# First version of a fused pre-norm decoder layer (windowed attention, retention cross-attention, shared FFN plus MoE) in raw Bass with hand-placed semaphores

A Trainium2 kernel in raw Bass, reviewed for correctness before it was run.

## The reference

~~~python
import numpy as np
import jax
import jax.numpy as jnp
def _softmax(x, axis=-1):
    return jax.nn.softmax(x, axis=axis)
def _gelu(x):
    return jax.nn.gelu(x, approximate=True)
def _silu(x):
    return jax.nn.silu(x)
def _sigmoid(x):
    return jax.nn.sigmoid(x)
def _layernorm(x, axis=-1, eps=1e-05):
    m = jnp.mean(x, axis=axis, keepdims=True)
    v = jnp.var(x, axis=axis, keepdims=True)
    return (x - m) / jnp.sqrt(v + eps)
def _scatter_add(tgt, idx, src, axis=0):
    return tgt.at[idx].add(src)
def _segment_sum(src, seg, n):
    return jax.ops.segment_sum(src, seg, n)
kernel_name = 'mk_decoder_preln_d1_seqx_r8_b1c0e4'
def setup_inputs(seed: int=0):
    np.random.seed(seed)
    _w = jnp.asarray
    def _rec_inputs():
        import jax
        import jax.numpy as jnp
        _rk = jax.random.key(seed)
        x = 7.22e-05 + 1 * jax.random.normal(jax.random.fold_in(_rk, 1), (16, 128, 256), jnp.float32)
        _lenS = 128 - jax.random.randint(jax.random.fold_in(_rk, 7), (16,), 0, max(1, 128 // 4) + 1, jnp.int32)
        _lenS2 = 128 - jax.random.randint(jax.random.fold_in(_rk, 8), (16,), 0, max(1, 128 // 4) + 1, jnp.int32)
        _ctx_2048P = jax.random.normal(jax.random.fold_in(_rk, 11), (16, 16, 256), jnp.float32)
        _ctx_2048c = jax.random.dirichlet(jax.random.fold_in(_rk, 511), 0.3 * jnp.ones((16,), jnp.float32), (16, 128))
        _ctx_2048t = jnp.einsum('bsk,bkd->bsd', _ctx_2048c, _ctx_2048P)
        _ctx_2048t = _ctx_2048t * jax.lax.rsqrt(jnp.mean(jnp.square(_ctx_2048t)) + 1e-12) * 0.953939
        ctx_2048 = 4.13588e-05 + 0.999923 * (_ctx_2048t + 0.3 * jax.random.normal(jax.random.fold_in(_rk, 611), (16, 128, 256), jnp.float32))
        return (x, ctx_2048)
    x, ctx_2048 = _rec_inputs()
    def _L0_attn_setup():
        import jax, jax.numpy as jnp
        import numpy as np
        D_MODEL = 256
        N_HEADS = 16
        D_HEAD = D_MODEL // N_HEADS
        WINDOW = 64
        SCALE = D_HEAD ** (-0.5)
        key = jax.random.key(seed)
        ks = jax.random.split(key, 5)
        B, S = (2, 512)
        x = jax.random.normal(ks[0], (B, S, D_MODEL), dtype=jnp.float32)
        W_qkv = jax.random.normal(ks[1], (D_MODEL, 3 * D_MODEL), dtype=jnp.float32) * D_MODEL ** (-0.5)
        b_qkv = jax.random.normal(ks[2], (3 * D_MODEL,), dtype=jnp.float32) * 0.02
        W_out = jax.random.normal(ks[3], (D_MODEL, D_MODEL), dtype=jnp.float32) * D_MODEL ** (-0.5)
        b_out = jax.random.normal(ks[4], (D_MODEL,), dtype=jnp.float32) * 0.02
        return {'x': x, 'W_qkv': W_qkv, 'b_qkv': b_qkv, 'W_out': W_out, 'b_out': b_out}
    _L0_attn_all = _L0_attn_setup()
    _L0_attn_in = {k: v for k, v in _L0_attn_all.items() if k in ('W_qkv', 'b_qkv', 'W_out', 'b_out')}
    del _L0_attn_all
    def _L0_xattn_setup():
        import jax, jax.numpy as jnp
        import numpy as np
        B, S, DIM, HD = (4, 128, 256, 128)
        H = DIM // HD
        GN_EPS = 0.001
        def _decay_masks(n_heads, seq_len):
            gam = 1.0 - 2.0 ** (-5.0 - jnp.arange(n_heads, dtype=jnp.float32))
            idx = jnp.arange(seq_len, dtype=jnp.float32)
            expo = idx[None, :] - idx[:, None]
            D = jnp.where(expo[None, :, :] <= 0, gam[:, None, None] ** expo[None, :, :], 0.0)
            return D / jnp.sqrt(D.sum(axis=-1))[:, None, :]
        key = jax.random.key(seed)
        ks = jax.random.split(key, 8)
        x = jax.random.normal(ks[0], (B, S, DIM), dtype=jnp.float32)
        k = jax.random.normal(ks[1], (B, S, DIM), dtype=jnp.float32)
        v = jax.random.normal(ks[2], (B, S, DIM), dtype=jnp.float32)
        Wh = jax.random.normal(ks[3], (H, HD, HD), dtype=jnp.float32) / np.sqrt(HD)
        wg_w = jax.random.normal(ks[4], (DIM, DIM), dtype=jnp.float32) / np.sqrt(DIM)
        wo_w = jax.random.normal(ks[5], (DIM, DIM), dtype=jnp.float32) / np.sqrt(DIM)
        gn_gamma = jnp.ones((DIM,), dtype=jnp.float32)
        gn_beta = jnp.zeros((DIM,), dtype=jnp.float32)
        return {'x': x, 'k': k, 'v': v, 'Wh': Wh, 'wg_w': wg_w, 'wo_w': wo_w, 'gn_gamma': gn_gamma, 'gn_beta': gn_beta}
    _L0_xattn_all = _L0_xattn_setup()
    _L0_xattn_in = {k: v for k, v in _L0_xattn_all.items() if k in ('Wh', 'wg_w', 'wo_w', 'gn_gamma', 'gn_beta')}
    del _L0_xattn_all
    def _L0_ffn_setup():
        import jax, jax.numpy as jnp
        import numpy as np
        DIM = 256
        N_EXPERTS = 8
        TOP_K = 2
        key = jax.random.key(seed)
        ks = jax.random.split(key, 5)
        x = jax.random.normal(ks[0], (4, 512, DIM), dtype=jnp.float32)
        W_up = jax.random.normal(ks[1], (DIM, DIM), dtype=jnp.float32) * (1.0 / np.sqrt(DIM))
        W_down = jax.random.normal(ks[2], (DIM, DIM), dtype=jnp.float32) * (1.0 / np.sqrt(DIM))
        W_gate = jax.random.normal(ks[3], (N_EXPERTS, DIM), dtype=jnp.float32) * (1.0 / np.sqrt(DIM))
        W_expert = jax.random.normal(ks[4], (DIM, DIM), dtype=jnp.float32) * (1.0 / np.sqrt(DIM))
        return {'x': x, 'W_up': W_up, 'W_down': W_down, 'W_gate': W_gate, 'W_expert': W_expert}
    _L0_ffn_all = _L0_ffn_setup()
    _L0_ffn_in = {k: v for k, v in _L0_ffn_all.items() if k in ('W_up', 'W_down', 'W_gate', 'W_expert')}
    del _L0_ffn_all
    return {'x': x, 'ctx_2048': ctx_2048, 'L0_attn_W_qkv': _L0_attn_in['W_qkv'], 'L0_attn_b_qkv': _L0_attn_in['b_qkv'], 'L0_attn_W_out': _L0_attn_in['W_out'], 'L0_attn_b_out': _L0_attn_in['b_out'], 'L0_xattn_Wh': _L0_xattn_in['Wh'], 'L0_xattn_wg_w': _L0_xattn_in['wg_w'], 'L0_xattn_wo_w': _L0_xattn_in['wo_w'], 'L0_xattn_gn_gamma': _L0_xattn_in['gn_gamma'], 'L0_xattn_gn_beta': _L0_xattn_in['gn_beta'], 'L0_ffn_W_up': _L0_ffn_in['W_up'], 'L0_ffn_W_down': _L0_ffn_in['W_down'], 'L0_ffn_W_gate': _L0_ffn_in['W_gate'], 'L0_ffn_W_expert': _L0_ffn_in['W_expert']}
def reference(x, ctx_2048, L0_attn_W_qkv, L0_attn_b_qkv, L0_attn_W_out, L0_attn_b_out, L0_xattn_Wh, L0_xattn_wg_w, L0_xattn_wo_w, L0_xattn_gn_gamma, L0_xattn_gn_beta, L0_ffn_W_up, L0_ffn_W_down, L0_ffn_W_gate, L0_ffn_W_expert):
    import jax
    import jax.numpy as jnp
    def _L0_attn_ref(x, W_qkv, b_qkv, W_out, b_out):
        import jax, jax.numpy as jnp
        import numpy as np
        D_MODEL = 256
        N_HEADS = 16
        D_HEAD = D_MODEL // N_HEADS
        WINDOW = 64
        SCALE = D_HEAD ** (-0.5)
        B, S, D = x.shape
        nb = S // WINDOW
        qkv = x @ W_qkv + b_qkv
        q, k, v = jnp.split(qkv, 3, axis=-1)
        def to_blocks(t):
            return t.reshape(B, nb, WINDOW, N_HEADS, D_HEAD).transpose(0, 3, 1, 2, 4)
        q, k, v = (to_blocks(q), to_blocks(k), to_blocks(v))
        scores = jnp.einsum('bhnqd,bhnkd->bhnqk', q, k) * SCALE
        causal = jnp.tril(jnp.ones((WINDOW, WINDOW), dtype=bool))
        scores = jnp.where(causal, scores, -jnp.inf)
        attn = jax.nn.softmax(scores, axis=-1)
        out = jnp.einsum('bhnqk,bhnkd->bhnqd', attn, v)
        out = out.transpose(0, 2, 3, 1, 4).reshape(B, S, D)
        return out @ W_out + b_out
    def _L0_xattn_ref(x, k, v, Wh, wg_w, wo_w, gn_gamma, gn_beta):
        import jax, jax.numpy as jnp
        import numpy as np
        B, S, DIM, HD = (4, 128, 256, 128)
        H = DIM // HD
        GN_EPS = 0.001
        def _decay_masks(n_heads, seq_len):
            gam = 1.0 - 2.0 ** (-5.0 - jnp.arange(n_heads, dtype=jnp.float32))
            idx = jnp.arange(seq_len, dtype=jnp.float32)
            expo = idx[None, :] - idx[:, None]
            D = jnp.where(expo[None, :, :] <= 0, gam[:, None, None] ** expo[None, :, :], 0.0)
            return D / jnp.sqrt(D.sum(axis=-1))[:, None, :]
        b, s, dim = x.shape
        h, hd, _ = Wh.shape
        xh = x.reshape(b, s, h, hd)
        kh = k.reshape(b, s, h, hd)
        vh = v.reshape(b, s, h, hd)
        Q = jnp.einsum('bshd,hde->bshe', xh, Wh)
        K = jnp.einsum('bshd,hde->bshe', kh, Wh)
        V = jnp.einsum('bshd,hde->bshe', vh, Wh)
        scores = jnp.einsum('bshe,bthe->bhst', Q, K) / jnp.sqrt(jnp.float32(hd))
        Dn = _decay_masks(h, s)
        masked = scores * Dn[None, :, :, :]
        A = jnp.maximum(jnp.abs(masked.sum(axis=0)), 1.0)
        O = jnp.einsum('hst,bthe->bshe', A, V).reshape(b, s, dim)
        mu = O.mean(axis=-1, keepdims=True)
        var = O.var(axis=-1, keepdims=True)
        Y = (O - mu) / jnp.sqrt(var + GN_EPS) * gn_gamma + gn_beta
        W = jax.nn.relu(x @ wg_w)
        return W * Y @ wo_w
    def _L0_ffn_ref(x, W_up, W_down, W_gate, W_expert):
        import jax, jax.numpy as jnp
        import numpy as np
        DIM = 256
        N_EXPERTS = 8
        TOP_K = 2
        logits = jnp.einsum('bsd,ed->bse', x, W_gate)
        routing_weights, selected_experts = jax.lax.top_k(logits, TOP_K)
        shared_out = jnp.einsum('bsd,od->bso', jax.nn.relu(jnp.einsum('bsd,od->bso', x, W_up)), W_down)
        rw = jax.nn.softmax(routing_weights, axis=-1)
        expert_out = jnp.einsum('bsd,do->bso', x, W_expert)
        moe_out = jnp.sum(rw, axis=-1, keepdims=True) * expert_out
        return shared_out + moe_out
    x = x + _L0_attn_ref(_layernorm(x, axis=-1), L0_attn_W_qkv, L0_attn_b_qkv, L0_attn_W_out, L0_attn_b_out)
    x = x + _L0_xattn_ref(_layernorm(x, axis=-1), ctx_2048, ctx_2048, L0_xattn_Wh, L0_xattn_wg_w, L0_xattn_wo_w, L0_xattn_gn_gamma, L0_xattn_gn_beta)
    x = x + _L0_ffn_ref(_layernorm(x, axis=-1), L0_ffn_W_up, L0_ffn_W_down, L0_ffn_W_gate, L0_ffn_W_expert)
    return x
_drawn_inputs = setup_inputs
def setup_inputs(seed=0):
    import zlib
    import numpy as np
    out = dict(_drawn_inputs(seed))
    spreads = {'L0_xattn_gn_gamma': (1.0, 0.2), 'L0_xattn_gn_beta': (0.0, 0.1)}
    factors = {'L0_attn_b_out': 3.044, 'L0_ffn_W_gate': 8.0}
    for name, (base, spread) in spreads.items():
        noise = np.random.default_rng([zlib.crc32(name.encode()), seed]).standard_normal(out[name].shape)
        drawn = base * np.exp(spread * noise) if base else spread * noise
        out[name] = jnp.asarray(drawn.astype(out[name].dtype))
    for name, factor in factors.items():
        out[name] = (out[name] * factor).astype(out[name].dtype)
    return out
~~~

## The kernel

A first version; none has passed the check yet.

The kernel runs the whole decoder layer on one core with activations resident in SBUF, handling the 16 sequences as eight chunks of two. The first pass pipelines windowed attention for chunk i with the cross-attention projections of chunk i-1, and accumulates the batch-summed retention scores in one PSUM bank. The second pass applies the shared retention matrix, group norm, gate and FFN. Scores, probabilities and transposed probabilities are double buffered, and all ordering between engines is by counting semaphores.

~~~python
from contextlib import ExitStack
import concourse.bass as bass
from concourse import mybir
ALU = mybir.AluOpType
ACT = mybir.ActivationFunctionType
F32 = mybir.dt.float32
BF16 = mybir.dt.bfloat16
AX_X = mybir.AxisListType.X
P = 128
LN_EPS = 1e-5
GN_EPS = 1e-3
WINDOW = 64
HEADS = 16
DH = 16
ATT_SCALE = float(DH) ** -0.5
def kernel_body(nc, x, ctx_in, w_qkv, b_qk, b_v, w_out, b_out, wh, wg, wo, gamma, beta,
                              w_up, w_down, w_gate, w_expert, ident_in, mask_sel_in, mask_in, decay_in, out):
    B, S, D = x.shape
    KT = D // P
    TPC = 2
    NC = B // TPC
    TOK = TPC * P
    NW = S // WINDOW
    HPH = HEADS // KT
    PAIRS = HEADS // 2
    VW = DH + 1
    E = w_gate.shape[0]
    assert S == P and D == 2 * P and NW == 2
    with ExitStack() as ctx:
        def sb(name, shape, dt=F32):
            return ctx.enter_context(nc.sbuf_tensor(name, shape, dt))
        def pb(name):
            return ctx.enter_context(nc.psum_tensor(name, [P, 512], F32))
        def sem(name):
            return ctx.enter_context(nc.semaphore(name))
        x_all = sb("x_all", [P, NC, TPC * D])
        v_all = sb("v_all", [P, KT, NC, TOK])
        wT_all = sb("wT_all", [P, KT, NC, TOK])
        wqkv_sb = sb("wqkv_sb", [P, KT, 3 * D])
        wout_sb = sb("wout_sb", [P, KT, D])
        wh_sb = sb("wh_sb", [P, KT, P])
        whT_sb = sb("whT_sb", [P, KT, P])
        gram_sb = sb("gram_sb", [P, KT, P])
        wg_sb = sb("wg_sb", [P, KT, D])
        wo_sb = sb("wo_sb", [P, KT, D])
        wup_sb = sb("wup_sb", [P, KT, D])
        wdn_sb = sb("wdn_sb", [P, KT, D])
        wgate_sb = sb("wgate_sb", [E, D])
        wupT_sb = sb("wupT_sb", [P, KT, D])
        wdnT_sb = sb("wdnT_sb", [P, KT, D])
        wex_sb = sb("wex_sb", [P, KT, D + E])
        bqk_sb = sb("bqk_sb", [P, 2 * KT])
        bv_sb = sb("bv_sb", [P, D])
        bout_sb = sb("bout_sb", [P, D])
        gb_sb = sb("gb_sb", [P, 2 * KT])
        ident = sb("ident", [P, P])
        mask_sel = sb("mask_sel", [P, P], BF16)
        mask = sb("mask", [P, WINDOW], BF16)
        decay = sb("decay", [P, KT, P])
        zeros = sb("zeros", [P, 2 * P], BF16)
        minus_half = sb("minus_half", [P, TPC])
        hn = sb("hn", [P, TPC, D])
        ctx_sb = sb("ctx_sb", [P, TPC, D])
        hT = sb("hT", [P, KT, TOK])
        kT = sb("kT", [P, KT, TOK])
        qT = sb("qT", [P, KT, TOK])
        k_heads = sb("k_heads", [P, KT, HPH, TOK])
        v_pairs = sb("v_pairs", [P, TPC, NW, PAIRS, 2, VW])
        probs = [sb(f"probs{n}", [P, HPH, WINDOW]) for n in range(2)]
        probsT = [sb(f"probsT{n}", [P, 512]) for n in range(2)]
        rowmax = sb("rowmax", [P, 2, HPH])
        rsum = sb("rsum", [P, TPC, HEADS])
        att = sb("att", [P, TPC, D])
        attT = sb("attT", [P, KT, TOK])
        x1n = sb("x1n", [P, TPC, D])
        x1nT = sb("x1nT", [P, KT, TOK])
        qpT = sb("qpT", [P, KT, TOK])
        ctxT = sb("ctxT", [P, KT, TOK])
        bn1, bn2, bn3, bn4 = (sb(f"bn{n}", [P, TPC, 6]) for n in range(1, 5))
        mv1, mv2, mv3, mv4 = (sb(f"mv{n}", [P, TPC, 2]) for n in range(1, 5))
        ve1, ve2, ve3, ve4 = (sb(f"ve{n}", [P, TPC]) for n in range(1, 5))
        rs1, rs2, rs3, rs4 = (sb(f"rs{n}", [P, TPC]) for n in range(1, 5))
        dec = sb("dec", [P, KT * P])
        dabs = sb("dabs", [P, KT * P])
        aT = sb("aT", [P, KT, P])
        on = sb("on", [P, TPC, D])
        yT = sb("yT", [P, KT, TOK])
        zT = sb("zT", [P, KT, TOK])
        x2n = sb("x2n", [P, TPC, D])
        x2nT = sb("x2nT", [P, KT, TOK])
        uT = sb("uT", [P, KT, TOK])
        top = sb("top", [P, TPC, 8])
        ldiff = sb("ldiff", [P, TPC])
        esec = sb("esec", [P, TPC])
        eden = sb("eden", [P, TPC])
        einv = sb("einv", [P, TPC])
        rw = sb("rw", [P, TPC])
        s_bank = [pb("s_bank0"), pb("s_bank1")]
        t_bank = [pb("t_bank0"), pb("t_bank1")]
        o_bank = pb("o_bank")
        g_bank = [pb("g_bank0"), pb("g_bank1")]
        c_bank = pb("c_bank")
        ld_x0, ld_x, ld_ctx, ld_wqkv, ld_const, ld_w = map(
            sem, "ld_x0 ld_x ld_ctx ld_wqkv ld_const ld_w".split())
        pool_const = sem("pool_const")
        turned, turned_out = sem("turned"), sem("turned_out")
        hT_ps, k_ps, q_ps, v_ps, attT_ps, y_ps = map(sem, "hT_ps k_ps q_ps v_ps attT_ps y_ps".split())
        x1nT_ps, w_ps, qp_ps, ctxT_ps, vx_ps, sc_ps = map(sem, "x1nT_ps w_ps qp_ps ctxT_ps vx_ps sc_ps".split())
        s_ps, pT_ps, pv_ps = map(sem, "s_ps pT_ps pv_ps".split())
        hT_sb, k_sb, q_sb, v_sb, attT_sb, x1_sb = map(sem, "hT_sb k_sb q_sb v_sb attT_sb x1_sb".split())
        x1nT_sb, w_sb, qp_sb, ctxT_sb, vx_sb = map(sem, "x1nT_sb w_sb qp_sb ctxT_sb vx_sb".split())
        max_sb, sub_sb, exp_sb, pT_sb, rsum_sb, att_sb = map(sem, "max_sb sub_sb exp_sb pT_sb rsum_sb att_sb".split())
        kh_dma = sem("kh_dma")
        st1, ag1, pe1, ps1, hn_sb, xb_sb = map(sem, "st1 ag1 pe1 ps1 hn_sb xb_sb".split())
        st2, ag2, pe2, ps2, x1n_sb = map(sem, "st2 ag2 pe2 ps2 x1n_sb".split())
        st3, ag3, pe3, ps3, on_sb = map(sem, "st3 ag3 pe3 ps3 on_sb".split())
        st4, ag4, pe4, ps4, x2n_sb = map(sem, "st4 ag4 pe4 ps4 x2n_sb".split())
        dec_sb, abs_sb, aT_sb = map(sem, "dec_sb abs_sb aT_sb".split())
        o_ps, yT_ps, z_ps, x2nT_ps, up_ps, ex_ps, dn_ps = map(sem, "o_ps yT_ps z_ps x2nT_ps up_ps ex_ps dn_ps".split())
        yT_sb, zT_sb, x2_sb, x2nT_sb, uT_sb = map(sem, "yT_sb zT_sb x2_sb x2nT_sb uT_sb".split())
        top_sb, ld_sb, es_sb, ed_sb, ei_sb, rw_sb, acc_sb, out_sb = map(
            sem, "top_sb ld_sb es_sb ed_sb ei_sb rw_sb acc_sb out_sb".split())
        st_out = sem("st_out")
        x_dram = x.rearrange("(c t) s d -> s c t d", t=TPC)
        ctx_dram = ctx_in.rearrange("(c t) s d -> s c t d", t=TPC)
        out_dram = out.rearrange("(c t) s d -> s c t d", t=TPC)
        def tiles(ap):
            return ap.rearrange("p (t d) -> p t d", t=TPC)
        def halves(bank, n=512):
            return bank[:, 0:n].rearrange("p (k n) -> p k n", k=KT)
        def split(w):
            return w.rearrange("(k p) n -> p k n", p=P)
        UNITS = TPC * KT
        NK = KT * HPH
        LOADS_CONST = 6
        LOADS_W = 11
        block = ctx.enter_context(nc.Block())
        @block.sync
        def _(sp):
            sp.dma_start(tiles(x_all[:, 0, :]), x_dram[:, 0]).then_inc(ld_x0, 16)
            sp.dma_start(x_all[:, 1:NC, :].rearrange("p c (t d) -> p c t d", t=TPC), x_dram[:, 1:NC]).then_inc(ld_x, 16)
            sp.dma_start(ctx_sb[:, :, :], ctx_dram[:, 0]).then_inc(ld_ctx, 16)
            def spread_keys(c):
                sp.wait_ge(k_sb, c + 1)
                for k in range(KT):
                    for h in range(HPH):
                        rows = slice(DH * h, DH * h + DH)
                        sp.dma_start(k_heads[rows, k, h, :], kT[rows, k, :]).then_inc(kh_dma, 16)
            sp.wait_ge(pool_const, 1)
            spread_keys(0)
            with sp.Fori(1, NC) as c:
                spread_keys(c)
                sp.wait_ge(ctxT_ps, c)
                sp.dma_start(ctx_sb[:, :, :], ctx_dram[:, c]).then_inc(ld_ctx, 16)
            with sp.Fori(0, NC) as c:
                sp.wait_ge(out_sb, TPC * (c + 1))
                sp.dma_start(out_dram[:, c], tiles(x_all[:, c, :])).then_inc(st_out, 16)
            sp.wait_ge(st_out, 16 * NC)
        @block.gpsimd
        def _(pool):
            pool.memset(minus_half[:, :], -0.5)
            pool.memset(zeros[:, :], 0.0)
            pool.memset(k_heads[:, :, :, :], 0.0).then_inc(pool_const, 1)
            pool.memset(v_pairs[:, :, :, :, :, :], 0.0).then_inc(pool_const, 1)
            pool.wait_ge(pool_const, 2)
            for h in range(2):
                rows = slice(WINDOW * h, WINDOW * h + WINDOW)
                last = pool.memset(v_pairs[rows, :, :, :, h, DH:VW], 1.0)
            last.then_inc(pool_const, 1)
            def rsqrt(c, mv, ve, rs, ag, pe, ps, eps):
                pool.wait_ge(ag, TPC * (c + 1))
                pool.tensor_scalar(ve[:, :], mv[:, :, 1], eps, None, ALU.add).then_inc(pe, 1)
                pool.wait_ge(pe, c + 1)
                pool.tensor_tensor(rs[:, :], ve[:, :], minus_half[:, :], ALU.pow).then_inc(ps, 1)
            def add_bias(c):
                pool.wait_ge(hn_sb, TPC * (c + 1))
                for t in range(TPC):
                    xt = x_all[:, c, t * D:(t + 1) * D]
                    pool.tensor_tensor(xt, xt, bout_sb[:, :], ALU.add).then_inc(xb_sb, 1)
            rsqrt(0, mv1, ve1, rs1, ag1, pe1, ps1, LN_EPS)
            pool.wait_ge(ld_w, LOADS_W * 16)
            add_bias(0)
            with pool.Fori(0, NC - 1) as i:
                rsqrt(i + 1, mv1, ve1, rs1, ag1, pe1, ps1, LN_EPS)
                add_bias(i + 1)
                rsqrt(i, mv2, ve2, rs2, ag2, pe2, ps2, LN_EPS)
            rsqrt(NC - 1, mv2, ve2, rs2, ag2, pe2, ps2, LN_EPS)
            rsqrt(0, mv3, ve3, rs3, ag3, pe3, ps3, GN_EPS)
            with pool.Fori(1, NC) as c:
                rsqrt(c, mv3, ve3, rs3, ag3, pe3, ps3, GN_EPS)
                rsqrt(c - 1, mv4, ve4, rs4, ag4, pe4, ps4, LN_EPS)
            rsqrt(NC - 1, mv4, ve4, rs4, ag4, pe4, ps4, LN_EPS)
        @block.scalar
        def _(act):
            act.dma_start(ident[:, :], ident_in).then_inc(ld_const, 16)
            act.dma_start(wqkv_sb[:, :, :], split(w_qkv)).then_inc(ld_wqkv, 16)
            act.dma_start(bqk_sb[:, :], b_qk).then_inc(ld_const, 16)
            act.dma_start(bv_sb[:, :], b_v).then_inc(ld_const, 16)
            act.dma_start(mask_sel[:, :], mask_sel_in).then_inc(ld_const, 16)
            act.dma_start(mask[:, :], mask_in).then_inc(ld_const, 16)
            act.dma_start(decay[:, :, :], decay_in).then_inc(ld_const, 16)
            act.dma_start(gb_sb[:, 0:KT], gamma).then_inc(ld_w, 16)
            act.dma_start(wh_sb[:, :, :], wh.rearrange("h d e -> d h e")).then_inc(ld_w, 16)
            act.dma_start(wup_sb[:, :, :], split(w_up)).then_inc(ld_w, 16)
            act.dma_start(wdn_sb[:, :, :], split(w_down)).then_inc(ld_w, 16)
            act.dma_start(wgate_sb[:, :], w_gate).then_inc(ld_w, 16)
            act.dma_start(wout_sb[:, :, :], split(w_out)).then_inc(ld_w, 16)
            act.dma_start(bout_sb[:, :], b_out).then_inc(ld_w, 16)
            act.dma_start(wg_sb[:, :, :], split(wg)).then_inc(ld_w, 16)
            act.dma_start(wo_sb[:, :, :], split(wo)).then_inc(ld_w, 16)
            act.dma_start(wex_sb[:, :, 0:D], split(w_expert)).then_inc(ld_w, 16)
            act.dma_start(gb_sb[:, KT:2 * KT], beta).then_inc(ld_w, 16)
            def hT_out(c):
                act.wait_ge(hT_ps, c + 1)
                act.activation(hT[:, :, :], halves(g_bank[0]), ACT.Copy).then_inc(hT_sb, 1)
            def k_out(c, bank):
                act.wait_ge(k_ps, c + 1)
                for k in range(KT):
                    last = act.activation(kT[:, k, :], halves(bank)[:, k, :], ACT.Identity,
                                          bias=bqk_sb[:, KT + k:KT + k + 1])
                last.then_inc(k_sb, 1)
            def q_out(c, bank):
                act.wait_ge(q_ps, c + 1)
                for k in range(KT):
                    last = act.activation(qT[:, k, :], halves(bank)[:, k, :], ACT.Identity,
                                          bias=bqk_sb[:, k:k + 1])
                last.then_inc(q_sb, 1)
            def exps(i, u):
                act.wait_ge(sub_sb, UNITS * i + u + 1)
                p = probs[u % 2]
                act.activation(p[:, :, :], p[:, :, :], ACT.Exp, scale=ATT_SCALE).then_inc(exp_sb, 1)
            def probsT_out(i, u):
                act.wait_ge(pT_ps, UNITS * i + u + 1)
                act.activation(probsT[u % 2][:, :], t_bank[u % 2][:, :], ACT.Copy).then_inc(pT_sb, 1)
            def attention(i, first, last):
                exps(i, 0)
                if not first:
                    act.wait_ge(x1nT_ps, i)
                    act.activation(x1nT[:, :, :], halves(g_bank[1]), ACT.Copy).then_inc(x1nT_sb, 1)
                exps(i, 1)
                probsT_out(i, 0)
                exps(i, 2)
                probsT_out(i, 1)
                exps(i, 3)
                if not first:
                    act.wait_ge(w_ps, i)
                    act.activation(wT_all[:, :, i - 1, :], halves(g_bank[0]), ACT.Relu).then_inc(w_sb, 1)
                probsT_out(i, 2)
                if not first:
                    act.wait_ge(qp_ps, i)
                    act.activation(qpT[:, :, :], halves(g_bank[1]), ACT.Copy).then_inc(qp_sb, 1)
                probsT_out(i, 3)
                if not last:
                    hT_out(i + 1)
                act.wait_ge(ctxT_ps, i + 1)
                act.activation(ctxT[:, :, :], halves(g_bank[1]), ACT.Copy).then_inc(ctxT_sb, 1)
                if not last:
                    k_out(i + 1, g_bank[0])
                    q_out(i + 1, g_bank[1])
                act.wait_ge(attT_ps, i + 1)
                act.activation(attT[:, :, :], halves(g_bank[1]), ACT.Copy).then_inc(attT_sb, 1)
                act.wait_ge(vx_ps, i + 1)
                act.activation(v_all[:, :, i, :], halves(g_bank[1]), ACT.Copy).then_inc(vx_sb, 1)
            act.wait_ge(ld_const, 16 * LOADS_CONST)
            hT_out(0)
            k_out(0, g_bank[1])
            q_out(0, g_bank[0])
            for n, (dst, src) in enumerate((
                    (whT_sb[:, :, :], halves(g_bank[0], KT * P)),
                    (wupT_sb[:, :, :], halves(g_bank[1])),
                    (wdnT_sb[:, :, :], halves(g_bank[0])),
                    (wex_sb[:, :, D:D + E], halves(g_bank[1], KT * E)),
                    (gram_sb[:, :, :], halves(g_bank[0], KT * P)))):
                act.wait_ge(turned, n + 1)
                act.activation(dst, src, ACT.Copy).then_inc(turned_out, 1)
            attention(0, True, False)
            with act.Fori(1, NC - 1) as i:
                attention(i, False, False)
            attention(NC - 1, False, True)
            act.wait_ge(x1nT_ps, NC)
            act.activation(x1nT[:, :, :], halves(g_bank[1]), ACT.Copy).then_inc(x1nT_sb, 1)
            act.wait_ge(w_ps, NC)
            act.activation(wT_all[:, :, NC - 1, :], halves(g_bank[0]), ACT.Relu).then_inc(w_sb, 1)
            act.wait_ge(qp_ps, NC)
            act.activation(qpT[:, :, :], halves(g_bank[1]), ACT.Copy).then_inc(qp_sb, 1)
            act.wait_ge(ld_w, 16 * LOADS_W)
            def y_out(c):
                act.wait_ge(yT_ps, c + 1)
                for k in range(KT):
                    act.activation(yT[:, k, :], halves(t_bank[0])[:, k, :], ACT.Identity,
                                   scale=gb_sb[:, k:k + 1], bias=gb_sb[:, KT + k:KT + k + 1]).then_inc(yT_sb, 1)
            def second(c, head, tail):
                if head:
                    act.wait_ge(x2nT_ps, c)
                    act.activation(x2nT[:, :, :], halves(t_bank[1]), ACT.Copy).then_inc(x2nT_sb, 1)
                if tail:
                    y_out(c)
                if head:
                    act.wait_ge(up_ps, c)
                    act.activation(uT[:, :, :], halves(s_bank[0]), ACT.Relu).then_inc(uT_sb, 1)
                    act.wait_ge(ld_sb, c)
                    act.activation(esec[:, :], ldiff[:, :], ACT.Exp).then_inc(es_sb, 1)
            second(0, False, True)
            with act.Fori(1, NC) as c:
                second(c, True, True)
            second(NC, True, False)
        @block.vector
        def _(dve):
            def norm_stats(c, src, bn, mv, st, ag):
                for t in range(TPC):
                    dve.bn_stats(bn[:, t, :], src(t)).then_inc(st, 1)
                dve.wait_ge(st, TPC * (c + 1))
                for t in range(TPC):
                    dve.bn_aggr(mv[:, t, :], bn[:, t, :]).then_inc(ag, 1)
            def normalize(c, src, dst, mv, rs, ps, done):
                dve.wait_ge(ps, c + 1)
                for t in range(TPC):
                    dve.tensor_scalar(dst[:, t, :], src(t), mv[:, t, 0:1], rs[:, t:t + 1],
                                      ALU.subtract, ALU.mult).then_inc(done, 1)
            def x_tile(c):
                return lambda t: x_all[:, c, t * D:(t + 1) * D]
            def o_tile(t):
                return o_bank[:, t * D:(t + 1) * D]
            def soften(i, u):
                bank = s_bank[u % 2][:, :].rearrange("p (h k) -> p h k", h=HPH)
                dve.wait_ge(s_ps, UNITS * i + u + 1)
                dve.tensor_reduce(rowmax[:, u % 2, :], bank, AX_X, ALU.max).then_inc(max_sb, 1)
                dve.wait_ge(max_sb, UNITS * i + u + 1)
                dve.tensor_tensor(probs[u % 2][:, :, :], bank,
                                  rowmax[:, u % 2, :].unsqueeze(2).broadcast_to([P, HPH, WINDOW]),
                                  ALU.subtract).then_inc(sub_sb, 1)
            def v_out(c, bank):
                dve.wait_ge(v_ps, c + 1)
                src = bank[:, :].rearrange("p (t j h d) -> p t j h d", t=TPC, h=2, d=DH)
                bias = bv_sb[:, :].rearrange("p (j h d) -> p j h d", h=2, d=DH)
                for w in range(NW):
                    for h in range(2):
                        wr = slice(WINDOW * w, WINDOW * w + WINDOW)
                        hr = slice(WINDOW * h, WINDOW * h + WINDOW)
                        last = dve.tensor_tensor(
                            v_pairs[hr, :, w, :, h, 0:DH], src[wr, :, :, h, :],
                            bias[wr, :, h, :].unsqueeze(1).broadcast_to([WINDOW, TPC, PAIRS, DH]), ALU.add)
                last.then_inc(v_sb, 1)
            def att_out(i, t):
                o = o_bank[:, 0:HEADS * VW].rearrange("p (h v) -> p h v", v=VW)
                dve.wait_ge(pv_ps, UNITS * i + KT * (t + 1))
                dve.reciprocal(rsum[:, t, :], o[:, :, DH]).then_inc(rsum_sb, 1)
                dve.wait_ge(rsum_sb, TPC * i + t + 1)
                dve.tensor_tensor(att[:, t, :].rearrange("p (h d) -> p h d", d=DH), o[:, :, 0:DH],
                                  rsum[:, t, :].unsqueeze(2).broadcast_to([P, HEADS, DH]),
                                  ALU.mult).then_inc(att_sb, 1)
            def x1_out(i):
                dve.wait_ge(y_ps, i + 1)
                dve.wait_ge(xb_sb, TPC * (i + 1))
                dve.tensor_tensor(x_all[:, i, :], g_bank[0][:, :], x_all[:, i, :], ALU.add).then_inc(x1_sb, 1)
                dve.wait_ge(x1_sb, i + 1)
                norm_stats(i, x_tile(i), bn2, mv2, st2, ag2)
                normalize(i, x_tile(i), x1n, mv2, rs2, ps2, x1n_sb)
            def attention(i, last):
                soften(i, 0)
                soften(i, 1)
                if not last:
                    norm_stats(i + 1, x_tile(i + 1), bn1, mv1, st1, ag1)
                soften(i, 2)
                soften(i, 3)
                if not last:
                    normalize(i + 1, x_tile(i + 1), hn, mv1, rs1, ps1, hn_sb)
                att_out(i, 0)
                att_out(i, 1)
                if not last:
                    v_out(i + 1, g_bank[0])
                x1_out(i)
            dve.wait_ge(ld_x0, 16)
            norm_stats(0, x_tile(0), bn1, mv1, st1, ag1)
            normalize(0, x_tile(0), hn, mv1, rs1, ps1, hn_sb)
            dve.wait_ge(ld_const, 16 * LOADS_CONST)
            dve.wait_ge(pool_const, 3)
            v_out(0, g_bank[1])
            dve.wait_ge(ld_x, 16)
            with dve.Fori(0, NC - 1) as i:
                attention(i, False)
            attention(NC - 1, True)
            dve.wait_ge(sc_ps, NC)
            dve.tensor_tensor(dec[:, :], c_bank[:, 0:KT * P], decay[:, :, :].rearrange("p k n -> p (k n)"),
                              ALU.mult).then_inc(dec_sb, 1)
            dve.wait_ge(dec_sb, 1)
            dve.scalar_tensor_tensor(out=dabs[:, :], in0=dec[:, :], scalar=-1.0, in1=dec[:, :],
                                     op0=ALU.mult, op1=ALU.max).then_inc(abs_sb, 1)
            dve.wait_ge(abs_sb, 1)
            dve.tensor_scalar(aT[:, :, :].rearrange("p k n -> p (k n)"), dabs[:, :], 1.0, None,
                              ALU.max).then_inc(aT_sb, 1)
            def o_norm(c):
                dve.wait_ge(o_ps, c + 1)
                norm_stats(c, o_tile, bn3, mv3, st3, ag3)
                normalize(c, o_tile, on, mv3, rs3, ps3, on_sb)
            def gate(c):
                dve.wait_ge(yT_sb, KT * (c + 1))
                dve.tensor_tensor(zT[:, :, :], yT[:, :, :], wT_all[:, :, c, :], ALU.mult).then_inc(zT_sb, 1)
            def x2_out(c):
                dve.wait_ge(z_ps, c + 1)
                dve.tensor_tensor(x_all[:, c, :], g_bank[1][:, :], x_all[:, c, :], ALU.add).then_inc(x2_sb, 1)
                dve.wait_ge(x2_sb, c + 1)
                norm_stats(c, x_tile(c), bn4, mv4, st4, ag4)
                normalize(c, x_tile(c), x2n, mv4, rs4, ps4, x2n_sb)
            def finish(c):
                dve.wait_ge(ex_ps, c + 1)
                for t, bank in enumerate((s_bank[1], g_bank[0])):
                    dve.max(top[:, t, :], bank[:, D:D + E]).then_inc(top_sb, 1)
                dve.wait_ge(top_sb, TPC * (c + 1))
                dve.tensor_tensor(ldiff[:, :], top[:, :, 1], top[:, :, 0], ALU.subtract).then_inc(ld_sb, 1)
                dve.wait_ge(es_sb, c + 1)
                dve.tensor_scalar(eden[:, :], esec[:, :], 1.0, None, ALU.add).then_inc(ed_sb, 1)
                dve.wait_ge(ed_sb, c + 1)
                dve.reciprocal(einv[:, :], eden[:, :]).then_inc(ei_sb, 1)
                dve.wait_ge(ei_sb, c + 1)
                for t in range(TPC):
                    last = dve.scalar_tensor_tensor(out=rw[:, t:t + 1], in0=esec[:, t:t + 1], scalar=einv[:, t:t + 1],
                                                    in1=einv[:, t:t + 1], op0=ALU.mult, op1=ALU.add)
                last.then_inc(rw_sb, 1)
                dve.wait_ge(dn_ps, c + 1)
                dve.tensor_tensor(x_all[:, c, :], c_bank[:, :], x_all[:, c, :], ALU.add).then_inc(acc_sb, 1)
                dve.wait_ge(rw_sb, c + 1)
                dve.wait_ge(acc_sb, c + 1)
                for t, bank in enumerate((s_bank[1], g_bank[0])):
                    xt = x_all[:, c, t * D:(t + 1) * D]
                    dve.scalar_tensor_tensor(out=xt, in0=bank[:, 0:D], scalar=rw[:, t:t + 1], in1=xt,
                                             op0=ALU.mult, op1=ALU.add).then_inc(out_sb, 1)
            o_norm(0)
            gate(0)
            o_norm(1)
            x2_out(0)
            with dve.Fori(1, NC - 1) as c:
                gate(c)
                o_norm(c + 1)
                x2_out(c)
                finish(c - 1)
            gate(NC - 1)
            x2_out(NC - 1)
            finish(NC - 2)
            finish(NC - 1)
        @block.tensor
        def _(pe):
            def turn(bank, src, done):
                for k in range(KT):
                    for t in range(TPC):
                        last = pe.transpose(bank[:, k * TOK + t * P:k * TOK + t * P + P], src(t, k), ident[:, :])
                last.then_inc(done, 1)
            def by_block(tile):
                return lambda t, k: tile[:, t, k * P:(k + 1) * P]
            def features(bank, w, col, srcT, done):
                for f in range(KT):
                    for k in range(KT):
                        last = pe.matmul(bank[:, f * TOK:(f + 1) * TOK], w[:, k, col + f * P:col + (f + 1) * P],
                                         srcT[:, k, :], start=(k == 0), stop=(k == KT - 1))
                last.then_inc(done, 1)
            def tokens(bank, srcT, w, col, done):
                for t in range(TPC):
                    for k in range(KT):
                        last = pe.matmul(bank[:, t * D:(t + 1) * D], srcT[:, k, t * P:(t + 1) * P],
                                         w[:, k, col:col + D], start=(k == 0), stop=(k == KT - 1))
                last.then_inc(done, 1)
            def scores(i, u, started):
                t, k = divmod(u, KT)
                bank = s_bank[u % 2]
                if started or u >= 2:
                    pe.wait_ge(sub_sb, UNITS * i + u - 1)
                if u == 0:
                    pe.wait_ge(kh_dma, 16 * NK * (i + 1))
                    pe.wait_ge(q_sb, i + 1)
                pe.matmul(bank[:, :], mask_sel[:, :], mask[:, :].unsqueeze(1).broadcast_to([P, HPH, WINDOW]),
                          start=True, stop=False, skip_group_check=True)
                for w in range(NW):
                    at = t * P + w * WINDOW
                    last = pe.matmul(bank[WINDOW * w:WINDOW * (w + 1), :], qT[:, k, at:at + WINDOW],
                                     k_heads[:, k, :, at:at + WINDOW], start=False, stop=True,
                                     skip_group_check=True)
                last.then_inc(s_ps, 1)
            def turn_probs(i, u, started):
                pe.wait_ge(exp_sb, UNITS * i + u + 1)
                if started or u >= 2:
                    pe.wait_ge(pT_sb, UNITS * i + u - 1)
                for j in range(HPH // 2):
                    src = probs[u % 2][:, 2 * j:2 * j + 2, :].rearrange("p h k -> p (h k)")
                    last = pe.transpose(t_bank[u % 2][:, j * P:(j + 1) * P], src, ident[:, :])
                last.then_inc(pT_ps, 1)
            def values(i, u, started):
                t, k = divmod(u, KT)
                pe.wait_ge(pT_sb, UNITS * i + u + 1)
                if u == 0:
                    pe.wait_ge(v_sb, i + 1)
                if k == 0 and (started or t):
                    pe.wait_ge(att_sb, TPC * i + t)
                for j in range(HPH // 2):
                    pair = k * HPH // 2 + j
                    for w in range(NW):
                        last = pe.matmul(
                            o_bank[WINDOW * w:WINDOW * (w + 1), pair * 2 * VW:(pair + 1) * 2 * VW],
                            probsT[u % 2][:, j * P + WINDOW * w:j * P + WINDOW * (w + 1)],
                            v_pairs[:, t, w, pair, :, :].rearrange("p h v -> p (h v)"), start=True, stop=True)
                last.then_inc(pv_ps, 1)
            def cross_turn(c):
                pe.wait_ge(x1n_sb, TPC * (c + 1))
                pe.wait_ge(vx_sb, c + 1)
                turn(g_bank[1], by_block(x1n), x1nT_ps)
            def cross_gate(c):
                pe.wait_ge(x1nT_sb, c + 1)
                pe.wait_ge(x1_sb, c + 1)
                features(g_bank[0], wg_sb, 0, x1nT, w_ps)
            def cross_queries(c):
                for h in range(KT):
                    last = pe.matmul(g_bank[1][:, h * TOK:(h + 1) * TOK], gram_sb[:, h, :], x1nT[:, h, :],
                                     start=True, stop=True)
                last.then_inc(qp_ps, 1)
            def cross_scores(c):
                pe.wait_ge(qp_sb, c + 1)
                for t in range(TPC):
                    for h in range(KT):
                        last = pe.matmul(c_bank[:, h * P:(h + 1) * P], ctxT[:, h, t * P:(t + 1) * P],
                                         qpT[:, h, t * P:(t + 1) * P], start=False, stop=True,
                                         skip_group_check=True)
                last.then_inc(sc_ps, 1)
            def attention(i, first, last):
                started = not first
                scores(i, 0, started)
                scores(i, 1, started)
                if not first:
                    cross_turn(i - 1)
                scores(i, 2, started)
                turn_probs(i, 0, started)
                scores(i, 3, started)
                turn_probs(i, 1, started)
                values(i, 0, started)
                if not first:
                    cross_gate(i - 1)
                turn_probs(i, 2, started)
                values(i, 1, started)
                if not first:
                    cross_queries(i - 1)
                turn_probs(i, 3, started)
                values(i, 2, started)
                values(i, 3, started)
                if not first:
                    cross_scores(i - 1)
                if not last:
                    pe.wait_ge(hn_sb, TPC * (i + 2))
                    if first:
                        pe.wait_ge(turned_out, 5)
                    else:
                        pe.wait_ge(w_sb, i)
                    turn(g_bank[0], by_block(hn), hT_ps)
                if first:
                    pe.wait_ge(turned_out, 4)
                else:
                    pe.wait_ge(qp_sb, i)
                pe.wait_ge(ld_ctx, 16 * (i + 1))
                turn(g_bank[1], by_block(ctx_sb), ctxT_ps)
                if not last:
                    pe.wait_ge(hT_sb, i + 2)
                    features(g_bank[0], wqkv_sb, D, hT, k_ps)
                    pe.wait_ge(ctxT_sb, i + 1)
                    features(g_bank[1], wqkv_sb, 0, hT, q_ps)
                    pe.wait_ge(k_sb, i + 2)
                    tokens(g_bank[0], hT, wqkv_sb, 2 * D, v_ps)
                    pe.wait_ge(q_sb, i + 2)
                else:
                    pe.wait_ge(ctxT_sb, i + 1)
                pe.wait_ge(att_sb, TPC * (i + 1))
                turn(g_bank[1], by_block(att), attT_ps)
                pe.wait_ge(attT_sb, i + 1)
                if not last:
                    pe.wait_ge(v_sb, i + 2)
                else:
                    pe.wait_ge(w_sb, i)
                tokens(g_bank[0], attT, wout_sb, 0, y_ps)
                for h in range(KT):
                    for t in range(TPC):
                        mm = pe.matmul(g_bank[1][:, h * TOK + t * P:h * TOK + (t + 1) * P],
                                       ctxT[:, h, t * P:(t + 1) * P], wh_sb[:, h, :], start=True, stop=True)
                mm.then_inc(vx_ps, 1)
            pe.wait_ge(ld_const, 16 * LOADS_CONST)
            pe.wait_ge(hn_sb, TPC)
            turn(g_bank[0], by_block(hn), hT_ps)
            pe.wait_ge(ld_wqkv, 16)
            pe.wait_ge(hT_sb, 1)
            features(g_bank[1], wqkv_sb, D, hT, k_ps)
            features(g_bank[0], wqkv_sb, 0, hT, q_ps)
            pe.wait_ge(k_sb, 1)
            tokens(g_bank[1], hT, wqkv_sb, 2 * D, v_ps)
            pe.wait_ge(ld_w, 16 * LOADS_W)
            pe.wait_ge(q_sb, 1)
            for h in range(KT):
                mm = pe.transpose(g_bank[0][:, h * P:(h + 1) * P], wh_sb[:, h, :], ident[:, :])
            mm.then_inc(turned, 1)
            pe.wait_ge(v_sb, 1)
            turn(g_bank[1], by_block(wup_sb), turned)
            pe.wait_ge(turned_out, 1)
            turn(g_bank[0], by_block(wdn_sb), turned)
            pe.wait_ge(turned_out, 2)
            for k in range(KT):
                mm = pe.transpose(g_bank[1][:, k * E:(k + 1) * E], wgate_sb[:, k * P:(k + 1) * P], ident[0:E, 0:E])
            mm.then_inc(turned, 1)
            pe.wait_ge(turned_out, 3)
            for h in range(KT):
                mm = pe.matmul(g_bank[0][:, h * P:(h + 1) * P], whT_sb[:, h, :], whT_sb[:, h, :], start=True, stop=True)
            mm.then_inc(turned, 1)
            pe.wait_ge(pool_const, 3)
            pe.matmul(c_bank[:, 0:KT * P], zeros[:, 0:P], zeros[:, 0:KT * P], start=True, stop=True,
                      skip_group_check=True)
            attention(0, True, False)
            with pe.Fori(1, NC - 1) as i:
                attention(i, False, False)
            attention(NC - 1, False, True)
            cross_turn(NC - 1)
            cross_gate(NC - 1)
            cross_queries(NC - 1)
            cross_scores(NC - 1)
            def cross_out(c):
                if type(c) is not int or c > 0:
                    pe.wait_ge(on_sb, TPC * c)
                for h in range(KT):
                    mm = pe.matmul(o_bank[:, :].rearrange("p (t h e) -> p t h e", t=TPC, h=KT)[:, :, h, :],
                                   aT[:, h, :], v_all[:, h, c, :], start=True, stop=True)
                mm.then_inc(o_ps, 1)
            def second(c, head, tail, more):
                if head:
                    pe.wait_ge(x2n_sb, TPC * c)
                    turn(t_bank[1], by_block(x2n), x2nT_ps)
                if tail:
                    pe.wait_ge(on_sb, TPC * (c + 1))
                    turn(t_bank[0], by_block(on), yT_ps)
                if more:
                    cross_out(c + 1)
                if head:
                    pe.wait_ge(x2nT_sb, c)
                    features(s_bank[0], wupT_sb, 0, x2nT, up_ps)
                if tail:
                    pe.wait_ge(zT_sb, c + 1)
                    tokens(g_bank[1], zT, wo_sb, 0, z_ps)
                if head:
                    if type(c) is not int or c > 1:
                        pe.wait_ge(out_sb, TPC * (c - 1))
                    for t, bank in enumerate((s_bank[1], g_bank[0])):
                        for k in range(KT):
                            mm = pe.matmul(bank[:, 0:D + E], x2nT[:, k, t * P:(t + 1) * P], wex_sb[:, k, :],
                                           start=(k == 0), stop=(k == KT - 1))
                    mm.then_inc(ex_ps, 1)
                    pe.wait_ge(uT_sb, c)
                    tokens(c_bank, uT, wdnT_sb, 0, dn_ps)
            pe.wait_ge(aT_sb, 1)
            cross_out(0)
            second(0, False, True, True)
            second(1, True, True, True)
            with pe.Fori(2, NC - 1) as c:
                second(c, True, True, True)
            second(NC - 1, True, True, False)
            second(NC, True, False, False)
def kernel(**inputs):
    import ml_dtypes
    import numpy as np
    import concourse.bacc as _bacc
    from concourse import mybir as _mybir
    from concourse.bass_utils import run_bass_kernel_spmd as _run
    a = {n: np.ascontiguousarray(v) for n, v in inputs.items()}
    b_qkv = a["L0_attn_b_qkv"]
    d = b_qkv.size // 3
    s = a["x"].shape[1]
    window = 64
    mask_sel = np.zeros((P, P), ml_dtypes.bfloat16)
    mask_sel[np.arange(P) % window, np.arange(P)] = 1
    mask = np.zeros((P, window), ml_dtypes.bfloat16)
    mask[:window][np.triu_indices(window, 1)] = -1e30
    heads = a["L0_xattn_Wh"].shape[0]
    hd = a["L0_xattn_Wh"].shape[1]
    gam = (1.0 - 2.0 ** (-5.0 - np.arange(heads))).astype(np.float32)
    idx = np.arange(s, dtype=np.float32)
    expo = idx[None, :] - idx[:, None]
    dm = np.where(expo[None] <= 0, gam[:, None, None] ** expo[None], np.float32(0)).astype(np.float32)
    dm = dm / np.sqrt(dm.sum(axis=-1))[:, None, :]
    decay = np.ascontiguousarray((dm / np.sqrt(np.float32(hd))).transpose(2, 0, 1), np.float32)
    arrays = {
        "x": a["x"], "ctx": a["ctx_2048"], "w_qkv": a["L0_attn_W_qkv"],
        "b_qk": b_qkv[:2 * d].reshape(2 * d // P, P).T,
        "b_v": np.broadcast_to(b_qkv[2 * d:], (P, d)),
        "w_out": a["L0_attn_W_out"], "b_out": np.broadcast_to(a["L0_attn_b_out"], (P, d)),
        "wh": a["L0_xattn_Wh"], "wg": a["L0_xattn_wg_w"], "wo": a["L0_xattn_wo_w"],
        "gamma": a["L0_xattn_gn_gamma"].reshape(d // P, P).T, "beta": a["L0_xattn_gn_beta"].reshape(d // P, P).T,
        "w_up": a["L0_ffn_W_up"], "w_down": a["L0_ffn_W_down"], "w_gate": a["L0_ffn_W_gate"],
        "w_expert": a["L0_ffn_W_expert"],
        "ident": np.eye(P, dtype=np.float32), "mask_sel": mask_sel, "mask": mask, "decay": decay,
    }
    arrays = {f"in_{n}_dram": np.ascontiguousarray(v) for n, v in arrays.items()}
    nc = _bacc.Bacc("TRN2", target_bir_lowering=False, num_devices=1)
    args = [nc.dram_tensor(n, v.shape, _mybir.dt.from_np(v.dtype), kind="ExternalInput").ap()
            for n, v in arrays.items()]
    args.append(nc.dram_tensor("out_0_dram", a["x"].shape, _mybir.dt.from_np(a["x"].dtype),
                               kind="ExternalOutput").ap())
    kernel_body(nc, *args)
    r = _run(nc, [arrays], core_ids=[0])
    return r.results[0]["out_0_dram"]
~~~

## The check

The check is the build for the chip, then a run in the instruction-level simulator with its race detector on. The run must end, and the outputs must be finite and agree with the reference within bounds. The ways it can end:

A. it passes
B. a data race: two accesses to the same memory (SBUF, PSUM or DRAM) that nothing orders, a PSUM bank conflict among them
C. a semaphore race: a wait that different increments can meet, or an increment or clear that is not ordered with a wait and can change what the wait sees
D. deadlock or hang: instructions wait on each other for ever, whether the build finds the cycle, the simulator stops, or the run times out
E. NaN or inf turns up in an output or on the way
F. wrong values: finite, but they differ from the reference by more than the check allows
G. a read of memory that was never written or still holds another tile's data, or an access out of bounds
H. the build refuses the kernel: no space, an operand or instruction that the hardware rules do not allow, or a check of the builder such as low-precision accumulation
I. the chip stops the program with an error

## The review, before the run

The sizes are NC=8, KT=2, TPC=2, UNITS=4, HPH=8. About 87 semaphores and all eight PSUM banks are used. The SBUF tiles stay well under the usable size.

**Least trusted place: `probs[u % 2]` in the first pass.** Three engines touch it.
- DVE writes it in `soften`, with `dve.tensor_tensor(probs[u % 2][:, :, :], bank, ...)`.
- ScalarE rewrites it in place in `exps`.
- PE reads it in `turn_probs`.

Units 0 and 2 share `probs[0]`, so the write in `soften(i, 2)` must follow both `exps(i, 0)` and `turn_probs(i, 0)`. The only cross-engine wait in `soften` is `dve.wait_ge(s_ps, UNITS * i + u + 1)`, which is `s_ps >= 3` for i=0, u=2. PE raises that count in `scores(i, 2, started)`, and the very next call is `turn_probs(i, 0, started)`. The count therefore arrives before the transposes are issued.

`scores(0, 2)` itself waited only for `sub_sb >= 1`. That proves DVE finished `soften(0, 0)` and says nothing about `exp_sb`. Between `soften(i, 1)` and `soften(i, 2)`, DVE runs only `norm_stats`, which waits on its own `st1`. No path leads from `exp_sb` or `pT_ps` back to DVE in that stretch.

Two pairs on `probs[0]` are thus unordered: ScalarE's exp against DVE's next write, and PE's transpose read against that write. Timing does not hide the second pair. After `s_ps` reaches 3, DVE does one 512-element reduce and then writes, while PE is doing four fp32 transposes from the same tile.

Units 1 and 3 have the same fault on `probs[1]`. `s_ps >= 4` comes from `scores(i, 3)`, ahead of `turn_probs(i, 1)`. Units 0 and 1 of the next chunk are safe, because `scores(i+1, 0)` follows every transpose of chunk i.

**Other first-pass buffers, found ordered.**
- `probsT`: `probsT_out(i, 2)` needs `pT_ps` from `turn_probs(i, 2)`, which PE issues after `values(i, 0)`.
- `s_bank` and `t_bank`: PE waits `sub_sb` or `pT_sb` at `UNITS * i + u - 1`, which is the previous user of the bank.
- `o_bank`: `values` with k=0 waits `att_sb >= TPC * i + t`.
- `kT` and `k_heads`: 16 DMAs give 256 per chunk. The wait is for the full `16 * NK * (i + 1)`, and the next spread needs `k_sb`, which follows it.
- `ctx_sb`: the reload waits `ctxT_ps >= c`, and PE waits `ld_ctx >= 16 * (i + 1)`.
- `g_bank`: each reuse follows `hT_sb`, `k_sb`, `q_sb`, `v_sb`, `ctxT_sb`, `attT_sb`, `vx_sb`, `x1nT_sb`, `x1_sb`, `w_sb`, `qp_sb` or `turned_out`. The setup turns match the ScalarE list for `turned` 1 to 5.
- `x_all`: `add_bias` waits `hn_sb`, and `x1_out` waits `xb_sb`.

**Counts.** `LOADS_CONST` is 6 and `LOADS_W` is 11, and both match the DMAs listed. `pool_const` reaches 3. Pool's `rsqrt` order (1, 2, then 3, 4) matches DVE's request order on every trip, so no deadlock was found.

**Second pass.** `on`, `x2n`, `yT`, `zT` and `uT` are protected by `o_ps`, `z_ps`, `yT_ps` and `up_ps`. The expert banks and `c_bank` wait `out_sb >= TPC * (c - 1)`, which is `finish(c - 2)`. `second(8)` needs 14, reached after `finish(6)`.

**PSUM accumulation.** The mask matmul opens each score bank over all partitions, and both score matmuls then accumulate. `c_bank` is opened once by a zero matmul, and no other `start=True` touches it until the second pass. The Trainium skill's PSUM page says a start clears the whole bank per quadrant, so this matters; closed regions in the other banks lose nothing by it.

**Numerics.** A mask of -1e30 is finite and the diagonal is always open. `gram` is Wh·Whᵀ, and `decay` is transposed to match `[key, head, query]`. The top-two weights sum to one. Layouts agree with the reference.

**Build.** Multi-dimensional memsets, `ALU.pow` on Pool and 3-D moving operands carry a small risk.

Chances: A 3%, B 87%, C 2%, D 1%, E 1%, F 2%, G 1%, H 3%, I 0%.

Forecast: B

## The result

The version failed with a data race.

~~~text
RaceCondition: Serialization hazard (Pool instruction with Q7 core 0 writing SBUF partitions 64-79 then Pool instruction with Q7 core 4 writing SBUF partitions 64-79): the earlier instruction is Pool instruction #10 and engine Pool is only synchronized with Pool instructions through #8 when the current instruction issues; two Q7 cores both reading, or both writing, the same 16 SBUF partitions at the same time can corrupt data and hang the Pool engine (seen on trn2 hardware). Make the Pool engine wait for the earlier instruction's completion before it issues the current one.
Earlier instruction:
I-137 :  PL Memset out=[dt.float32@v_pairs_set+69665:[[1088, 64], [34, 32]]] mode=Const constant=1065353216  update:S[pool_const]++1
Current instruction:
I-139 :  PL TensorScalarPtr wait:S[ag1]>=2 out=[dt.float32@ve1_set:[[2, 128], [1, 2]]] in=[dt.float32@mv1_set+1:[[4, 128], [2, 2]], 0.00001] op0=AluOpType.add reverse0=False op1=AluOpType.bypass reverse1=False apply_transpose=False is_tensor_scalar_addr=False is_scalar_tensor_tensor=False is_tensor_tensor_scan=False negate_second_output=False  update:S[pe1]++1
~~~

## The repair

A later version passed the same check. Against the failing version:

~~~diff
--- before.py
+++ after.py
@@ -58,7 +58,7 @@
         mask = sb("mask", [P, WINDOW], BF16)
         decay = sb("decay", [P, KT, P])
         zeros = sb("zeros", [P, 2 * P], BF16)
-        minus_half = sb("minus_half", [P, TPC])
+        minus_half, ln_eps, gn_eps = (sb(n, [P, TPC]) for n in ("minus_half", "ln_eps", "gn_eps"))
         hn = sb("hn", [P, TPC, D])
         ctx_sb = sb("ctx_sb", [P, TPC, D])
         hT = sb("hT", [P, KT, TOK])
@@ -159,17 +159,19 @@
         @block.gpsimd
         def _(pool):
             pool.memset(minus_half[:, :], -0.5)
+            pool.memset(ln_eps[:, :], LN_EPS)
+            pool.memset(gn_eps[:, :], GN_EPS)
             pool.memset(zeros[:, :], 0.0)
             pool.memset(k_heads[:, :, :, :], 0.0).then_inc(pool_const, 1)
             pool.memset(v_pairs[:, :, :, :, :, :], 0.0).then_inc(pool_const, 1)
             pool.wait_ge(pool_const, 2)
             for h in range(2):
                 rows = slice(WINDOW * h, WINDOW * h + WINDOW)
-                last = pool.memset(v_pairs[rows, :, :, :, h, DH:VW], 1.0)
-            last.then_inc(pool_const, 1)
+                pool.memset(v_pairs[rows, :, :, :, h, DH:VW], 1.0).then_inc(pool_const, 1)
+                pool.wait_ge(pool_const, 3 + h)
             def rsqrt(c, mv, ve, rs, ag, pe, ps, eps):
                 pool.wait_ge(ag, TPC * (c + 1))
-                pool.tensor_scalar(ve[:, :], mv[:, :, 1], eps, None, ALU.add).then_inc(pe, 1)
+                pool.tensor_tensor(ve[:, :], mv[:, :, 1], eps[:, :], ALU.add).then_inc(pe, 1)
                 pool.wait_ge(pe, c + 1)
                 pool.tensor_tensor(rs[:, :], ve[:, :], minus_half[:, :], ALU.pow).then_inc(ps, 1)
             def add_bias(c):
@@ -177,19 +179,19 @@
                 for t in range(TPC):
                     xt = x_all[:, c, t * D:(t + 1) * D]
                     pool.tensor_tensor(xt, xt, bout_sb[:, :], ALU.add).then_inc(xb_sb, 1)
-            rsqrt(0, mv1, ve1, rs1, ag1, pe1, ps1, LN_EPS)
+            rsqrt(0, mv1, ve1, rs1, ag1, pe1, ps1, ln_eps)
             pool.wait_ge(ld_w, LOADS_W * 16)
             add_bias(0)
             with pool.Fori(0, NC - 1) as i:
-                rsqrt(i + 1, mv1, ve1, rs1, ag1, pe1, ps1, LN_EPS)
+                rsqrt(i + 1, mv1, ve1, rs1, ag1, pe1, ps1, ln_eps)
                 add_bias(i + 1)
-                rsqrt(i, mv2, ve2, rs2, ag2, pe2, ps2, LN_EPS)
-            rsqrt(NC - 1, mv2, ve2, rs2, ag2, pe2, ps2, LN_EPS)
-            rsqrt(0, mv3, ve3, rs3, ag3, pe3, ps3, GN_EPS)
+                rsqrt(i, mv2, ve2, rs2, ag2, pe2, ps2, ln_eps)
+            rsqrt(NC - 1, mv2, ve2, rs2, ag2, pe2, ps2, ln_eps)
+            rsqrt(0, mv3, ve3, rs3, ag3, pe3, ps3, gn_eps)
             with pool.Fori(1, NC) as c:
-                rsqrt(c, mv3, ve3, rs3, ag3, pe3, ps3, GN_EPS)
-                rsqrt(c - 1, mv4, ve4, rs4, ag4, pe4, ps4, LN_EPS)
-            rsqrt(NC - 1, mv4, ve4, rs4, ag4, pe4, ps4, LN_EPS)
+                rsqrt(c, mv3, ve3, rs3, ag3, pe3, ps3, gn_eps)
+                rsqrt(c - 1, mv4, ve4, rs4, ag4, pe4, ps4, ln_eps)
+            rsqrt(NC - 1, mv4, ve4, rs4, ag4, pe4, ps4, ln_eps)
         @block.scalar
         def _(act):
             act.dma_start(ident[:, :], ident_in).then_inc(ld_const, 16)
@@ -306,10 +308,13 @@
             second(NC, True, False)
         @block.vector
         def _(dve):
-            def norm_stats(c, src, bn, mv, st, ag):
+            def norm_stats(c, src, bn, mv, st, ag, source=None):
+                dve.wait_ge(ld_x0, 16)
+                if source is not None:
+                    dve.wait_ge(source, c + 1)
                 for t in range(TPC):
                     dve.bn_stats(bn[:, t, :], src(t)).then_inc(st, 1)
-                dve.wait_ge(st, TPC * (c + 1))
+                dve.drain()
                 for t in range(TPC):
                     dve.bn_aggr(mv[:, t, :], bn[:, t, :]).then_inc(ag, 1)
             def normalize(c, src, dst, mv, rs, ps, done):
@@ -321,11 +326,13 @@
                 return lambda t: x_all[:, c, t * D:(t + 1) * D]
             def o_tile(t):
                 return o_bank[:, t * D:(t + 1) * D]
-            def soften(i, u):
+            def soften(i, u, started):
                 bank = s_bank[u % 2][:, :].rearrange("p (h k) -> p h k", h=HPH)
                 dve.wait_ge(s_ps, UNITS * i + u + 1)
                 dve.tensor_reduce(rowmax[:, u % 2, :], bank, AX_X, ALU.max).then_inc(max_sb, 1)
                 dve.wait_ge(max_sb, UNITS * i + u + 1)
+                if started or u >= 2:
+                    dve.wait_ge(pT_ps, UNITS * i + u - 1)
                 dve.tensor_tensor(probs[u % 2][:, :, :], bank,
                                   rowmax[:, u % 2, :].unsqueeze(2).broadcast_to([P, HPH, WINDOW]),
                                   ALU.subtract).then_inc(sub_sb, 1)
@@ -353,16 +360,15 @@
                 dve.wait_ge(y_ps, i + 1)
                 dve.wait_ge(xb_sb, TPC * (i + 1))
                 dve.tensor_tensor(x_all[:, i, :], g_bank[0][:, :], x_all[:, i, :], ALU.add).then_inc(x1_sb, 1)
-                dve.wait_ge(x1_sb, i + 1)
-                norm_stats(i, x_tile(i), bn2, mv2, st2, ag2)
+                norm_stats(i, x_tile(i), bn2, mv2, st2, ag2, x1_sb)
                 normalize(i, x_tile(i), x1n, mv2, rs2, ps2, x1n_sb)
-            def attention(i, last):
-                soften(i, 0)
-                soften(i, 1)
+            def attention(i, started, last):
+                soften(i, 0, started)
+                soften(i, 1, started)
                 if not last:
                     norm_stats(i + 1, x_tile(i + 1), bn1, mv1, st1, ag1)
-                soften(i, 2)
-                soften(i, 3)
+                soften(i, 2, started)
+                soften(i, 3, started)
                 if not last:
                     normalize(i + 1, x_tile(i + 1), hn, mv1, rs1, ps1, hn_sb)
                 att_out(i, 0)
@@ -374,12 +380,13 @@
             norm_stats(0, x_tile(0), bn1, mv1, st1, ag1)
             normalize(0, x_tile(0), hn, mv1, rs1, ps1, hn_sb)
             dve.wait_ge(ld_const, 16 * LOADS_CONST)
-            dve.wait_ge(pool_const, 3)
+            dve.wait_ge(pool_const, 4)
             v_out(0, g_bank[1])
             dve.wait_ge(ld_x, 16)
-            with dve.Fori(0, NC - 1) as i:
-                attention(i, False)
-            attention(NC - 1, True)
+            attention(0, False, False)
+            with dve.Fori(1, NC - 1) as i:
+                attention(i, True, False)
+            attention(NC - 1, True, True)
             dve.wait_ge(sc_ps, NC)
             dve.tensor_tensor(dec[:, :], c_bank[:, 0:KT * P], decay[:, :, :].rearrange("p k n -> p (k n)"),
                               ALU.mult).then_inc(dec_sb, 1)
@@ -390,8 +397,7 @@
             dve.tensor_scalar(aT[:, :, :].rearrange("p k n -> p (k n)"), dabs[:, :], 1.0, None,
                               ALU.max).then_inc(aT_sb, 1)
             def o_norm(c):
-                dve.wait_ge(o_ps, c + 1)
-                norm_stats(c, o_tile, bn3, mv3, st3, ag3)
+                norm_stats(c, o_tile, bn3, mv3, st3, ag3, o_ps)
                 normalize(c, o_tile, on, mv3, rs3, ps3, on_sb)
             def gate(c):
                 dve.wait_ge(yT_sb, KT * (c + 1))
@@ -399,10 +405,10 @@
             def x2_out(c):
                 dve.wait_ge(z_ps, c + 1)
                 dve.tensor_tensor(x_all[:, c, :], g_bank[1][:, :], x_all[:, c, :], ALU.add).then_inc(x2_sb, 1)
-                dve.wait_ge(x2_sb, c + 1)
-                norm_stats(c, x_tile(c), bn4, mv4, st4, ag4)
+                norm_stats(c, x_tile(c), bn4, mv4, st4, ag4, x2_sb)
                 normalize(c, x_tile(c), x2n, mv4, rs4, ps4, x2n_sb)
             def finish(c):
+                dve.wait_ge(ld_x0, 16)
                 dve.wait_ge(ex_ps, c + 1)
                 for t, bank in enumerate((s_bank[1], g_bank[0])):
                     dve.max(top[:, t, :], bank[:, D:D + E]).then_inc(top_sb, 1)
@@ -603,7 +609,7 @@
             for h in range(KT):
                 mm = pe.matmul(g_bank[0][:, h * P:(h + 1) * P], whT_sb[:, h, :], whT_sb[:, h, :], start=True, stop=True)
             mm.then_inc(turned, 1)
-            pe.wait_ge(pool_const, 3)
+            pe.wait_ge(pool_const, 4)
             pe.matmul(c_bank[:, 0:KT * P], zeros[:, 0:P], zeros[:, 0:KT * P], start=True, stop=True,
                       skip_group_check=True)
             attention(0, True, False)
~~~

## Which parts matter

Each of these was run through the same check:

- only the part of the repair at lines 61 to 162 (from `minus_half = sb("minus_half", [P, TPC])`) of the failing version: failed with a data race, as before
- the repair without its part at lines 168 to 180 (from `last = pool.memset(v_pairs[rows, :, :, :, h, DH:VW], 1.0)`) of the failing version: was refused by the build ("AssertionError: Scalar1 must be a float or in SBUF/PSUM, got SBTensorHandle(name='ln_eps', shape=VecI64([128, 2]), dtype=dt.float32, base_partition=0, manual_sbuf_range=None, manual_base_name=None, donated_from=None) /   line 703, in kernel: kernel_body(nc, *args) /   line 159, in kernel_body: @block.gpsimd")
- the repair without its part at lines 393 to 606 (from `dve.wait_ge(o_ps, c + 1)`) of the failing version: passed the check

## Why

**The fault.** The message names Pool instruction #10, `I-137`, a memset of `v_pairs` with `out=[dt.float32@v_pairs_set+69665:[[1088, 64], [34, 32]]]`. One partition of `v_pairs` holds 2·2·8·2·17 = 1088 elements. The offset 69665 is 64·1088 + 33, so the memset starts at partition 64, at element 33 of each pair. That is the h = 1 trip of `last = pool.memset(v_pairs[rows, :, :, :, h, DH:VW], 1.0)`, and its `update:S[pool_const]++1` is `last.then_inc(pool_const, 1)`.

The current instruction is `I-139`, the `pool.tensor_scalar(ve[:, :], mv[:, :, 1], eps, None, ALU.add)` of the first `rsqrt(0, mv1, ...)`. It covers 128 partitions from partition 0.

The two write different tensors, so no byte is shared. What they share includes partitions 64-79. According to the message, Q7 core 0 serves those partitions in the memset and core 4 serves them in the tensor_scalar. This fits a core count that begins at an instruction's own start partition. Two cores may then be writing the same 16 partitions at once.

Nothing on Pool orders the pair. Its only wait on `pool_const` is `pool.wait_ge(pool_const, 2)`, before the loop. That fits "only synchronized with Pool instructions through #8", with #8 the full-height zeroing of `v_pairs`. The wait on `ag1` does not help either. DVE raises `ag1` in `norm_stats(0, ...)` after waiting only on `ld_x0` and `st1`, and its `dve.wait_ge(pool_const, 3)` comes later, after `normalize`.

**What removes it.** The repair makes each ones-memset increment `pool_const` and adds `pool.wait_ge(pool_const, 3 + h)` on Pool. Before `rsqrt(0, ...)` issues, Pool has waited for 4, so the h = 1 memset is complete. This orders the two instructions and is what the message asks for, so it is a cure and not a way of hiding the pair. Every other Pool instruction starts at partition 0, the h = 0 memset covering 64 partitions and the rest 128, so no other open pair of this kind was found by reading.

No run isolates these lines. Leaving out their part was refused by the build, because `ln_eps` was still passed to `tensor_scalar`.

The smallest repair of this pair that the evidence supports is one `pool.wait_ge(pool_const, 3)` after the loop of the failing version (not run); it would leave the second fault below open. The intermediate wait at 3 is not called for by the message. The h = 0 memset covers partitions 0-63 and the h = 1 memset 64-127, so they share none.

**What has nothing to do with it.**
- The eps tiles and their memsets alone failed as before. With `tensor_tensor` the add still covers 128 partitions, so the same pair would remain.
- The part from line 393 to 606 is not needed, since the repair passed without it. It holds the changes in `o_norm`, `x2_out` and `finish`, and PE's wait at 4. PE and DVE both reach their `pool_const` waits after something that follows `ps1`, and Pool raises `ps1` only after its own wait for 4.
- The `norm_stats` changes, `dve.drain()` among them, do not touch the Pool pair. They were not run apart.

**A second fault, by reading.** The `pT_ps` wait added in `soften` closes the reuse of `probs[u % 2]`, which the failing version left unordered. No run shown reports it. The run could not have reached it first: scores need `q_sb`, which needs `hn`, which needs `ps1`, which follows the refused Pool instruction. Whether the checker would have reported it next is not settled.

## On a chip

It may fail there: the tool message says that two Q7 cores writing the same 16 partitions at once can corrupt data and hang the Pool engine, and that this was seen on trn2 hardware. The Trainium skill's GPSIMD Engine Reference supports the premise that consecutive Pool instructions are no barrier between cores; that this kernel in particular would be hit was not run on a chip.

## The review in hindsight

The letter was right, but the cause named was not the one reported. The review chose `probs[u % 2]`, which by reading is a real unordered reuse and which the repair also closes. It lies later in the run than the Pool fault.

The Pool block was passed with "`pool_const` reaches 3" and a check of the `rsqrt` order. It says nothing of whether Pool's own instructions are ordered with one another. The code showed a `pool.wait_ge(pool_const, 2)` before the memsets on `v_pairs[rows, ...]`, whose second trip starts at partition 64. It showed no Pool wait on the third increment before a 128-partition instruction.

The skill page says that Pool cores are not synchronised between instructions, which was reason to look there. Its warning there is of reading what another core wrote, however, and it gives core k partitions 16k to 16k+15. The rule for two writes to disjoint bytes, and core 0 serving partitions 64-79, come from the tool message alone.

## What to carry to other kernels

On Pool, treat consecutive instructions as unordered between cores. When two instructions both read, or both write, common partitions but start at different ones, in either order, make Pool itself wait for the earlier one's completion before it issues the later, even if the two touch different tensors. A semaphore that the instruction increments orders nothing on Pool unless Pool waits on it, directly or through another engine that has waited on it. A run may stop at its first fault, as this one did, so a second unordered reuse found by reading still has to be repaired.
